# A change to a kernel

A Trainium2 kernel in raw Bass. Each change is traced through the code before it is run; then its result is given, and at the end why.

## The inputs

The reference program's inputs, by name, type and shape:

~~~text
L0_attn_hidden_states: float32 [8, 256, 512]
L0_attn_w_in: float32 [1284, 512]
L0_attn_conv_w: float32 [768, 4]
L0_attn_conv_b: float32 [768]
L0_attn_A_log: float32 [4]
L0_attn_D: float32 [4]
L0_attn_dt_bias: float32 [4]
L0_attn_w_out: float32 [512, 512]
L0_attn_ln1_w: float32 [512]
L0_attn_ln2_w: float32 [512]
L0_attn_gate_w: float32 [1792, 512]
L0_attn_up_w: float32 [1792, 512]
L0_attn_down_w: float32 [512, 1792]
L0_ffn_W_up: float32 [512, 512]
L0_ffn_gate_w: float32 [4, 512]
L0_ffn_expert_bias: float32 [4]
L0_ffn_lora_A: float32 [4, 8, 512]
L0_ffn_lora_B: float32 [4, 512, 8]
~~~

## The kernel

This version passes the check below. Parts that the changes do not touch are left out, as marked.

~~~python
from contextlib import ExitStack
import concourse.bass as bass
from concourse import mybir
F32 = mybir.dt.float32
F16 = mybir.dt.float16
BF16 = mybir.dt.bfloat16
I32 = mybir.dt.int32
ALU = mybir.AluOpType
ACT = mybir.ActivationFunctionType
AX = mybir.AxisListType
P = 128
D = 512
KB = D // P
# ... lines 14 to 16 left out
H = 4
TAPS = 4
FBLK = 14
XBC = 6
# ... lines 21 to 25 left out
AHEAD = 1
S_GU = 10
S_DOWN = S_GU + 2 * EARLY
S_MIX = S_DOWN + AHEAD
S_LATE = S_MIX + 3 * (FBLK - EARLY)
# ... lines 31 to 33 left out
def s_gate(f):
    return S_GU + 2 * f if f < EARLY else S_MIX + 3 * (f - EARLY)
def s_up(f):
    return s_gate(f) + 1
def s_down(f):
    if f < AHEAD:
        return S_DOWN + f
    return S_MIX + 3 * (f - AHEAD) + 2 if f < AHEAD + FBLK - EARLY else S_LATE + f - AHEAD - FBLK + EARLY
# ... lines 42 to 52 left out
        self.eng, self.sem, self.per = eng, sem, per
    def group(self, g):
        self.g, self.k = g, 0
    def __call__(self, ins, wait=True):
# ... lines 57 to 62 left out
def build(nc, x, w_in, w_dt, w_out, w_gate, w_up, w_down, w_lin, w_gl, lora_b, cols, rows, ln_rows, out):
    x_g = x.rearrange("(g t p) d -> g p t d", t=TILES, p=P)
    out_g = out.rearrange("(g t p) d -> g t p d", t=TILES, p=P)
    ctx = ExitStack()
    with ctx:
# ... lines 68 to 72 left out
        def sem(name):
            if name not in made:
                made[name] = ctx.enter_context(nc.semaphore(name))
            return made[name]
# ... lines 77 to 79 left out
        dt_raw = sb("dt_raw", [P, KB, H])[:]
        dt_w = sb("dt_w", [P, 2, KB, H], F16)
        gl_w = sb("gl_w", [P, 2, KB, E + E * R], F16)
        lora_1 = sb("lora_b_1", [4 * E * R, D], BF16)
        lora_2 = sb("lora_b_2", [2 * E * R, D], BF16)
        colt = sb("cols_t", [P, 30])
        conv_w, conv_b = colt[:, 0:24], colt[:, 24:30]
        lnt = sb("ln_rows_t", [P, 2, D])
        rowt = sb("rows_t", [P, 16])
        neg_a = sb("neg_a", [P, H])
        cw = sb("conv_ws", [P, XBC * TAPS])
# ... lines 91 to 100 left out
        xa = sb("xa", [P, TILES, D])
        h01 = sb("h01", [P, TILES, D])
        hn = sb("hn", [P, TILES, D])
# ... lines 104 to 121 left out
        h1b = sb("h1b", [P, TILES, D])
# ... lines 123 to 134 left out
        h3 = sb("h3", [P, TILES, D])
# ... lines 136 to 159 left out
        T_IN, T_GATE, T_UP, T_DOWN, T_LIN = range(5)
        inv_in, inv_gate, inv_up, inv_down_w, inv_lin = [iv[:, t:t + 1] for t in range(5)]
        inv_dt, inv_gl = inv_in, inv_lin
        CHAINS = [(T_IN, T_GATE), (T_GATE, T_DOWN), (T_DOWN, T_LIN + 1)]
# ... lines 164 to 168 left out
        PIECES = [(T_IN, a, a + 2) for a in range(0, 10, 2)]
        PIECES += [(t, a, b) for a, b in FS for t in (T_GATE, T_UP)]
        PIECES += [(T_DOWN, a, b) for a, b in ((0, AHEAD), (AHEAD, 5), (5, 8), (8, 11), (11, FBLK))]
        PIECES += [(T_LIN, 0, KB)]
        SOURCE = {T_IN: w_in, T_GATE: w_gate, T_UP: w_up, T_DOWN: w_down, T_LIN: w_lin}
        SLOT = {T_IN: lambda u: u, T_GATE: s_gate, T_UP: s_up, T_DOWN: s_down, T_LIN: lambda k: S_LIN + k}
        def pieces_of(t):
            return [n for n, p in enumerate(PIECES) if p[0] == t]
        def raw_of(n):
            t, a, b = PIECES[n]
            first, step = SLOT[t](a) + SHIFT, SLOT[t](a + 1) - SLOT[t](a) if b > a + 1 else 1
            return W[:, first:first + step * (b - a - 1) + 1:step]
        IN, GATE, UP, DOWN, LIN = [pieces_of(t) for t in range(5)]
        def slots(t, *us):
            return [SLOT[t](u) for u in us]
        later = {f: [(T_GATE, slots(T_GATE, f + EARLY)), (T_UP, slots(T_UP, f + EARLY)),
                     (T_DOWN, slots(T_DOWN, f + AHEAD))] for f in range(FBLK - EARLY)}
        later[FBLK - EARLY] = [(T_DOWN, slots(T_DOWN, *range(FBLK - EARLY + AHEAD, FBLK)))]
# ... lines 187 to 189 left out
        matrix_of = {SLOT[t](u): t for t, a, b in PIECES for u in range(a, b)}
        def wait_split(eng, units):
            eng.wait_ge(split, max(units) + 1)
        def gram_of(t):
            bank, at = {T_IN: (0, 0), T_GATE: (0, 1), T_UP: (1, 1), T_DOWN: (0, 2), T_LIN: (1, 2)}[t]
            return ACC[bank][:, at * P:(at + 1) * P]
        def head(g):
            return g == 0
        def bank(g, n):
            return WA[n] if head(g) else WA[[2, 0, 1][n]]
        def in_bank(b):
            return WA[[2, 0, 1][b]]
        def z_bank(g, b):
            return GU[b] if head(g) else bank(g, b)
# ... lines 204 to 209 left out
        def conv_in(g, c):
            if head(g) and c >= 2:
                return first_conv[:, c - 2]
            return in_bank(c // 2)[:, c % 2 * SEQ:(c % 2 + 1) * SEQ]
        def xw_of(g):
            return first_xw if head(g) else xw
        def ce_of(g):
            return first_ce if head(g) else ce
        def alone(g):
            return g == GROUPS - 1
        def h3t_bank(g, b):
            return GU[0] if alone(g) and b == 1 else WC
        def u_bank(g, j):
            return ACC[j] if alone(g) else WC
        split, small_split = sem("split"), sem("small_split")
# ... lines 225 to 230 stand in the diff
        def prev(g, per, k, eng, s):
            if g > 0:
                eng.wait_ge(s, g * per - per + k)
        block = ctx.enter_context(nc.Block())
        def steps(step):
            for t in range(1, GROUPS + 2):
                a, b, c = [g if 0 <= g < GROUPS else None for g in (t, t - 1, t - 2)]
                step(a, b, c)
        @block.sync
        def _(sp):
            def load_piece(n):
                t, a, b = PIECES[n]
                v = SOURCE[t][a:b]
# ... lines 244 to 260 stand in the diff
                                       rows[:, j].rearrange("p s d -> p (s d)")).then_inc(done, 16)
            def a_x(g):
                sp.wait_ge(sem("h0_ready"), g * 2)
                sp.dma_start(xa[:], x_g[g]).then_inc(x_loaded, 16)
            def a_t1(g):
                sp.wait_ge(sem("z_ps_ready"), g * 2)
                sp.wait_ge(sem("dt_ps_ready"), g)
                for j in range(TILES):
                    sp.wait_ge(sem("hn_split"), g * 2 + j - 1)
                    transposed(ht, rows_1, j, ht_loaded)
            def a_t2(g):
                prev(g - 1, FBLK, FBLK, sp, sem("gu_ready"))
                for j in range(TILES):
                    sp.wait_ge(sem("h2_split"), g * 2 + j - 1)
                    transposed(h2t[g % 2], rows_2, j, h2t_loaded)
            def c_x(g):
                if g > 0:
                    sp.wait_ge(sem("out_ready"), g * 2)
                if g == 0:
                    wait_split(sp, order)
                sp.dma_start(x1[:], x_g[g]).then_inc(xc_loaded, 16)
            def c_t3(g):
                prev(g, 2, 2, sp, sem("u_ps_ready"))
                for j in range(TILES):
                    sp.wait_ge(sem("h3_split"), g * 2 + j + 1)
                    transposed(h3t, rows_3, j, h3t_loaded)
            def c_store(g):
                for j in range(TILES):
                    sp.wait_ge(sem("out_ready"), g * 2 + j + 1)
                    sp.dma_start(out_g[g, j], h3[:, j]).then_inc(stored, 16)
            def step(a, b, c):
                following = a is not None and a + 1 < GROUPS
                if following:
                    a_x(a + 1)
                if c is not None and not alone(c):
                    c_t3(c)
                if following:
                    a_t1(a + 1)
                if a is not None:
                    a_t2(a)
                if c is not None:
# ... lines 302 to 308 stand in the diff
        @block.gpsimd
        def _(pool):
            nc.gpsimd.memset(ident[:], 0.0).then_inc(masks_made, 1)
            nc.gpsimd.memset(tri[:], 1.0).then_inc(masks_made, 1)
            nc.gpsimd.memset(below[:], 1.0).then_inc(masks_made, 1)
            nc.gpsimd.memset(ones[:], 1.0).then_inc(masks_made, 1)
            nc.gpsimd.memset(c_half[:, 0:2], -0.5).then_inc(masks_made, 1)
            nc.gpsimd.memset(c_half[:, 2:4], -1.0).then_inc(masks_made, 1)
            pool.wait_ge(masks_made, 6)
            nc.gpsimd.affine_select(out=ident[:], in_=ident[:], compare_op=ALU.not_equal, fill=1.0, base=0,
                                    pattern=[[-1, P]], channel_multiplier=1).then_inc(masks_made, 1)
# ... lines 320 to 335 left out
            def a_scan_in(g):
                pool.wait_ge(sem("a_ready"), g + 1)
                for j in range(TILES):
                    if j == 0:
                        prev(g, 3, 3, pool, sem("dec_ps_ready"))
                    nc.gpsimd.tensor_tensor(ra[:, j], tri[:].unsqueeze(1).broadcast_to([P, H, P]),
                                            a_t[:, j].unsqueeze(2).broadcast_to([P, H, P]), ALU.mult)\
                        .then_inc(sem("ra_ready"), 1)
            def a_tdt(g):
                for j in range(TILES):
                    nc.gpsimd.tensor_tensor(tdt[:, j], tri[:].unsqueeze(1).broadcast_to([P, H, P]),
                                            dts[:, 4, j].unsqueeze(2).broadcast_to([P, H, P]), ALU.mult)\
                        .then_inc(sem("tdt_ready"), 1)
            def a_xd(g):
                prev(g, 2, 2, pool, sem("o_ps_ready"))
                pool.wait_ge(sem("xbc_ready"), g * 3 + 1)
                for h in range(H):
                    nc.gpsimd.tensor_scalar(y[:, h], xbc[:, 0], rowt[:, 4 + h:5 + h], None, ALU.mult)\
                        .then_inc(sem("xd_ready"), 1)
            def a_xw(g):
# ... lines 356 to 358 left out
                nc.gpsimd.tensor_tensor(xw_of(g), tok[:, 0].unsqueeze(1).broadcast_to([P, H, P]),
                                        w0[:].unsqueeze(2).broadcast_to([P, H, P]), ALU.mult)\
                    .then_inc(sem("xw_ready"), 1)
            def a_ce(g):
                pool.wait_ge(sem("exp_ready"), g * 3 + 3)
                if head(g):
# ... lines 365 to 367 left out
            def a_rms(g):
                pool.wait_ge(sem("sumsq_ready"), g * 2 + 2)
                chain_r.group(g)
                inv_std(chain_r, ss[:, 1], ss[:, 0], 1.0 / D, EPS, sem("rms_ready"))
# ... lines 372 to 402 left out
                a_norm(0)
                a_scan_in(0)
                a_tdt(0)
                a_xd(0)
                a_xw(0)
                a_ce(0)
                a_norm(1)
                a_rms(0)
            first()
            steps(step)
        @block.scalar
# ... lines 414 to 420 stand in the diff
                eng.wait_ge(sem("small_scaled"), 1 + (t == T_LIN))
                nc.scalar.activation(w[:, 0], raw, ACT.Copy).then_inc(sem("small_hi"), 1)
            def upper_halves(units):
                for u in units:
                    t = matrix_of[u]
                    if u >= SHIFT:
                        wait_split(eng, [u - SHIFT])
                    eng.wait_ge(sem("scale_ready"), chain_of[t] + 1)
                    nc.scalar.activation(Wh[:, u, 0], W[:, u + SHIFT], ACT.Copy, scale=sv[:, t:t + 1])\
                        .then_inc(sem("hi_done"), 1)
            def prepare(f):
                for t, units in later.get(f, []):
                    upper_halves(units)
# ... lines 434 to 437 left out
                    eng.wait_ge(sem("ht_ps_ready"), b + 1)
                    nc.scalar.activation(ht[:, 0, 2 * b:2 * b + 2].rearrange("p k s -> p (k s)"),
                                         WA[b][:], ACT.Copy).then_inc(sem("ht_hi"), 1)
            def a_hi1(g):
                eng.wait_ge(sem("rstd2_a_ready"), g + 1)
                eng.wait_ge(sem("dec_ps_ready"), g * 3)
                for j in range(TILES):
                    eng.wait_ge(sem("centered"), g * 2 + j + 1)
                    nc.scalar.activation(rows_1[:, j, 0], centered[:, j], ACT.Copy, scale=s_a[:, 1, j:j + 1])\
                        .then_inc(sem("hn_hi"), 1)
            def a_conv(g, b):
                eng.wait_ge(sem("xbc_ps_ready"), g * 3 + b + 1)
                src = in_bank(b)
                if b == 0:
                    prev(g, 3, 3, eng, sem("dec_ps_ready"))
                    prev(g, 2, 2, eng, sem("att_ps_ready"))
                    prev(g, 1, 1, eng, sem("ce_ready"))
                    prev(g, 4, 4, eng, sem("xd_ready"))
                    prev(g - 1, 32, 32, eng, h2t_loaded)
                for m in range(2):
                    c = 2 * b + m
                    nc.scalar.activation(xbc[:, c], src[:, m * SEQ:(m + 1) * SEQ], ACT.Identity,
                                         bias=conv_b[:, c:c + 1],
                                         scale=cw[:, c * TAPS + TAPS - 1:c * TAPS + TAPS])\
                        .then_inc(sem("tap_ready"), 1)
                if head(g) and b > 0:
                    nc.scalar.activation(first_conv[:, 2 * b - 2:2 * b],
# ... lines 465 to 470 left out
            def a_z(g, b):
                eng.wait_ge(sem("z_ps_ready"), g * 2 + b + 1)
                prev(g, 2, 2, eng, sem("y_ready"))
                nc.scalar.activation(sz[:, 2 * b:2 * b + 2], z_bank(g, b)[:].rearrange("p (m s) -> p m s", m=2),
                                     ACT.Silu, scale=inv_in).then_inc(sem("sz_ready"), 1)
            def a_dt(g):
                eng.wait_ge(sem("dtv_ready"), g + 1)
                chain_a(nc.scalar.activation(dts[:, 1], dts[:, 0], ACT.Abs))
                chain_a(nc.scalar.activation(dts[:, 2], dts[:, 1], ACT.Exp, scale=-1.0))
                nc.scalar.activation(dts[:, 3], dts[:, 2], ACT.Ln, bias=1.0).then_inc(sem("log_ready"), 1)
            def a_tok(g):
                eng.wait_ge(sem("tok_ps_ready"), g + 1)
                prev(g, 2, 2, eng, sem("y_ps_ready"))
                nc.scalar.activation(tok[:].rearrange("p m s -> p (m s)"), bank(g, 2)[:, 0:3 * P], ACT.Copy)\
                    .then_inc(sem("tok_ready"), 1)
            def a_exp(g, n):
# ... lines 487 to 489 left out
                if n == 2 and not head(g):
# ... lines 491 to 494 left out
            def a_state(g):
                eng.wait_ge(sem("st_ps_ready"), g + 1)
                nc.scalar.activation(xw_of(g).rearrange("p h q -> p (h q)"), bank(g, 2)[:], ACT.Copy)\
                    .then_inc(sem("state_ready"), 1)
# ... lines 499 to 508 left out
            def a_t2(g):
                for b in range(2):
                    eng.wait_ge(sem("h2t_ps_ready"), b + 1)
                    nc.scalar.activation(h2t[0][:, 0, 2 * b:2 * b + 2].rearrange("p k s -> p (k s)"),
                                         WA[b][:], ACT.Copy).then_inc(sem("h2t_hi"), 1)
# ... lines 514 to 547 left out
            A_AT = {0: lambda g: (g == 1 and a_conv(g, 0), a_conv(g, 1)), 1: lambda g: (a_conv(g, 2), a_silu(g, 0)),
                    2: lambda g: (a_silu(g, 1), a_z(g, 0), a_dt(g)),
                    3: lambda g: (a_silu(g, 2), a_z(g, 1)),
                    4: lambda g: (a_tok(g), a_exp(g, 0), a_exp(g, 1)), 6: lambda g: (a_exp(g, 2), a_state(g)),
                    8: lambda g: a_sumsq(g, 0), 9: lambda g: a_sumsq(g, 1), 11: lambda g: a_hi2(g)}
            NEXT_AT = {10: lambda g: a_hi1(g), 13: lambda g: a_conv(g, 0)}
            C_AT = {4: lambda g: (c_t3(g, 0), c_t3(g, 1)) if alone(g) else c_hi3(g), 7: lambda g: c_zt(g),
                    10: lambda g: c_u(g, 0), 11: lambda g: c_u(g, 1)}
            def step(a, b, c):
                if a is not None:
                    chain_a.group(a)
                for f in range(FBLK):
# ... lines 560 to 563 left out
                        b_hi(b, f)
                    if a is not None and f in A_AT:
                        A_AT[f](a)
                    if c is not None and f in C_AT:
                        C_AT[f](c)
                    if a is not None and a + 1 < GROUPS and f in NEXT_AT:
                        NEXT_AT[f](a + 1)
                if a is not None:
                    chain_a.close()
            def first():
                chain_a.group(0)
# ... lines 575 to 587 stand in the diff
                a_exp(0, 2)
                a_silu(0, 1)
# ... lines 590 to 603 stand in the diff
        @block.vector
        def _(dve):
            setup = Chain(dve, sem("dve_setup"), 0)
            setup.group(0)
            chain_a = Chain(dve, sem("dve_a"), 17)
            chain_stats = Chain(dve, sem("dve_stats"), 3)
            chain_c = Chain(dve, sem("dve_c"), 19)
            def ln_row(n):
                if True:
                    m, r = bound[:, 6 + n:7 + n], bound[:, 8 + n:9 + n]
                    setup(nc.vector.tensor_reduce(m, lnt[:, n], AX.X, ALU.max, apply_absolute_value=True))
                    setup(nc.vector.tensor_scalar(m, m, TINY, ROOT_D / TOP, ALU.max, ALU.mult))
                    setup(nc.vector.reciprocal(r, m))
                    setup(nc.vector.tensor_single_scalar(ln_scale[:, n:n + 1].bitcast(I32), r.bitcast(I32), POW2,
                                                         ALU.bitwise_and))
                    setup(nc.vector.reciprocal(m, ln_scale[:, n:n + 1]))
                    setup(nc.vector.tensor_scalar(lnt[:, n], lnt[:, n], ln_scale[:, n:n + 1], None, ALU.mult))
            inv_ln = [bound[:, 6:7], bound[:, 7:8]]
            def prep_norms(t):
                dve.wait_ge(sem("gram_ready"), t + 1)
                setup(nc.vector.tensor_reduce(big[:, t:t + 1], gram_of(t), AX.X, ALU.max))
                if t in (T_IN, T_LIN):
                    top = small_top[:, t // T_LIN:t // T_LIN + 1]
                    setup(nc.vector.tensor_tensor(big[:, t:t + 1], big[:, t:t + 1], top, ALU.max))
            def small_max(raw, n):
                m = small_top[:, n:n + 1]
                setup(nc.vector.tensor_reduce(m, raw, AX.XY, ALU.max, apply_absolute_value=True))
                setup(nc.vector.tensor_tensor(m, m, m, ALU.mult))
            def prep_diag(c):
                t0, t1 = CHAINS[c]
                for t in range(t0, t1):
                    prep_norms(t)
                for t in range(t0, t1):
                    nc.vector.tensor_scalar(square[:, (t - t0) * P:(t - t0 + 1) * P], ident[:], big[:, t:t + 1],
                                            None, ALU.mult).then_inc(sem("diag_ready"), 1)
            def prep_scale(c):
                t0, t1 = CHAINS[c]
                m, s = big[:, t0:t1], sv[:, t0:t1]
                dve.wait_ge(sem("spread_ready"), c + 1)
                setup(nc.vector.tensor_reduce(m, WC[:, 0:(t1 - t0) * P].rearrange("p (t n) -> p t n", n=P),
                                              AX.X, ALU.max))
                setup(nc.vector.tensor_scalar(m, m, TINY_SQ, BF_SLACK, ALU.max, ALU.mult))
                setup(nc.vector.tensor_single_scalar(m.bitcast(I32), m.bitcast(I32), 24, ALU.logical_shift_right))
                setup(nc.vector.tensor_scalar(m.bitcast(I32), m.bitcast(I32), -1, EXP_TOP, ALU.mult, ALU.add))
                nc.vector.tensor_single_scalar(s.bitcast(I32), m.bitcast(I32), 23, ALU.logical_shift_left)\
                    .then_inc(sem("scale_ready"), 1)
                dve.wait_ge(sem("scale_ready"), c + 1)
            def prep_inverse(c):
                t0, t1 = CHAINS[c]
                s, r = sv[:, t0:t1], iv[:, t0:t1]
                setup(nc.vector.reciprocal(r, s))
                if c == 0:
                    setup(nc.vector.tensor_scalar(r, r, inv_ln[0], None, ALU.mult))
                    setup(nc.vector.tensor_scalar(cw[:], conv_w, inv_in, None, ALU.mult))
                    dve.wait_ge(sem("exp_a_log"), 1)
                    setup(nc.vector.tensor_scalar(neg_a[:], neg_a[:], -1.0, None, ALU.mult))
                if c == 1:
                    setup(nc.vector.tensor_scalar(r, r, inv_ln[1], None, ALU.mult))
                    setup(nc.vector.tensor_scalar(act_scale, inv_gate, inv_up, 2.0 ** 45, ALU.mult, ALU.mult))
                    setup(nc.vector.reciprocal(act_scale, act_scale))
                    setup(nc.vector.tensor_scalar(up_to_act, act_scale, inv_up, None, ALU.mult))
                if c == 2:
                    setup(nc.vector.tensor_scalar(inv_lin, inv_lin, 1.0 / ACT_SCALE, None, ALU.mult))
                    setup(nc.vector.reciprocal(inv_down, act_scale))
                    setup(nc.vector.tensor_scalar(inv_down, inv_down, inv_down_w, None, ALU.mult))
            def prep_small(t, part):
                raw, w, n = (dt_raw, dt_w, 0) if t == T_IN else (gl_raw, gl_w, 1)
                if part == 0:
                    nc.vector.tensor_scalar(raw, raw, sv[:, t:t + 1], None, ALU.mult)\
                        .then_inc(sem("small_scaled"), 1)
                else:
                    dve.wait_ge(sem("small_hi"), 1 + n)
                    nc.vector.tensor_tensor(w[:, 1], raw, w[:, 0], ALU.subtract).then_inc(small_split, 1)
            def prep_lora():
                n = E * R
                setup(nc.vector.tensor_copy(lora_1[:], lora_raw))
                setup(nc.vector.tensor_tensor(lora_rest, lora_raw, lora_1[:], ALU.subtract))
                setup(nc.vector.tensor_copy(lora_2[0:n], lora_rest[0:n]))
                setup(nc.vector.tensor_tensor(lora_2[0:n], lora_rest[0:n], lora_2[0:n], ALU.subtract))
                setup(nc.vector.tensor_copy(lora_2[n:2 * n], lora_raw[n:2 * n]))
# ... lines 684 to 686 left out
            def lower_halves(units):
                for u in units:
                    t = matrix_of[u]
                    dve.wait_ge(sem("hi_done"), u + 1)
                    nc.vector.scalar_tensor_tensor(Wh[:, u, 1], W[:, u + SHIFT], sv[:, t:t + 1], Wh[:, u, 0],
                                                   ALU.mult, ALU.subtract).then_inc(split, 1)
            def prepare(f):
                for t, units in later.get(f, []):
                    lower_halves(units)
                if f == 12:
                    prep_small(T_LIN, 0)
                    prep_small(T_LIN, 1)
# ... lines 699 to 705 left out
            def a_stats(g):
                dve.wait_ge(x_loaded, g * 16 + 16)
                prev(g, 1, 1, dve, sem("rstd_a_ready"))
                chain_stats.group(g)
                stats(chain_stats, xa, stats_a, mv_a, sem("stats_a_ready"))
            def first_norm():
                dve.wait_ge(sem("stats_a_ready"), 1)
                for j in range(TILES):
                    nc.vector.scalar_tensor_tensor(hn[:, j], xa[:, j], mv_a[:, j, 0:1], lnt[:, 0],
# ... lines 715 to 720 left out
            def a_center(g):
                dve.wait_ge(sem("stats_a_ready"), g + 1)
                for j in range(TILES):
                    nc.vector.scalar_tensor_tensor(centered[:, j], xa[:, j], mv_a[:, j, 0:1], lnt[:, 0],
                                                   ALU.subtract, ALU.mult).then_inc(sem("centered"), 1)
            def a_h0(g):
                dve.wait_ge(sem("rstd_a_ready"), g + 1)
                prev(g, 1, 1, dve, sem("h1b_ready"))
                for j in range(TILES):
                    nc.vector.tensor_scalar(h01[:, j], xa[:, j], mv_a[:, j, 0:1], s_a[:, 0, j:j + 1],
                                            ALU.subtract, ALU.mult).then_inc(sem("h0_ready"), 1)
# ... lines 732 to 737 left out
            def a_lo1(g):
                for j in range(TILES):
                    dve.wait_ge(sem("hn_hi"), g * 2 + j - 1)
                    nc.vector.scalar_tensor_tensor(rows_1[:, j, 1], centered[:, j], s_a[:, 1, j:j + 1], rows_1[:, j, 0],
                                                   ALU.mult, ALU.subtract).then_inc(sem("hn_split"), 1)
            def a_conv(g, b):
                dve.wait_ge(sem("tap_ready"), g * XBC + 2 * b + 2)
                if head(g) and b > 0:
                    dve.wait_ge(sem("conv_in_ready"), b)
                for k in range(TAPS - 1):
                    late = TAPS - 1 - k
                    for m in range(2):
                        c = 2 * b + m
                        ins = nc.vector.scalar_tensor_tensor(
                            xbc[:, c, late:], conv_in(g, c)[:, 0:SEQ - late], cw[:, c * TAPS + k:c * TAPS + k + 1],
# ... lines 753 to 761 left out
            def a_dtv(g):
                dve.wait_ge(sem("dt_ps_ready"), g + 1)
                nc.vector.scalar_tensor_tensor(
                    dts[:, 0], WC[:, 0:TILES * H].rearrange("p (t h) -> p t h", h=H), inv_dt,
                    rowt[:, 8:12].unsqueeze(1).broadcast_to([P, TILES, H]), ALU.mult, ALU.add)\
                    .then_inc(sem("dtv_ready"), 1)
            def a_dt(g):
# ... lines 769 to 780 left out
                nc.vector.tensor_tensor(a_t[:], dts[:, 4], neg_a[:].unsqueeze(1).broadcast_to([P, TILES, H]),
# ... lines 782 to 797 left out
            def a_y(g, j):
                dve.wait_ge(sem("y_ps_ready"), g * 2 + j + 1)
                dve.wait_ge(sem("xd_ready"), g * 4 + 4)
                dve.wait_ge(sem("sz_ready"), g * 2 + 2)
                q = slice(j * P, j * P + P)
                chain_a(nc.vector.tensor_tensor(y[:, :, q], bank(g, j)[:].rearrange("p (h q) -> p h q", h=H),
                                                y[:, :, q], ALU.add))
                nc.vector.tensor_tensor(y[:, :, q], y[:, :, q], sz[:, :, q], ALU.mult)\
                    .then_inc(sem("y_ready"), 1)
            def a_h1(g, j):
                dve.wait_ge(sem("o_ps_ready"), g * 2 + j + 1)
                nc.vector.tensor_tensor(h01[:, j], o_bank(g, j)[:], h01[:, j], ALU.add)\
                    .then_inc(sem("h1_ready"), 1)
            def first_h2(j):
                dve.wait_ge(sem("rms_ready"), 1)
                nc.vector.scalar_tensor_tensor(hn[:, j], h01[:, j], ss[:, 1, j:j + 1], lnt[:, 1],
                                               ALU.mult, ALU.mult).then_inc(sem("h2_ready"), 1)
            def a_weight(g):
                dve.wait_ge(sem("sumsq_ready"), g * 2 + 2)
                for j in range(TILES):
                    dve.wait_ge(sem("h1_ready"), g * 2 + j + 1)
                    nc.vector.tensor_tensor(hn[:, j], h01[:, j], lnt[:, 1], ALU.mult)\
# ... lines 820 to 825 left out
            def a_t2(g):
                for b in range(2):
                    dve.wait_ge(sem("h2t_hi"), b + 1)
                    nc.vector.tensor_tensor(h2t[0][:, 1, 2 * b:2 * b + 2].rearrange("p k s -> p (k s)"), WA[b][:],
                                            h2t[0][:, 0, 2 * b:2 * b + 2].rearrange("p k s -> p (k s)"),
                                            ALU.subtract).then_inc(sem("h2t_ready"), 1)
# ... lines 832 to 882 left out
            def c_route(g):
                dve.wait_ge(sem("lg_ps_ready"), g + 1)
                src = WC[:, 0:TILES * (E + E * R)].rearrange("p (t n) -> p t n", t=TILES)
                chain_c(nc.vector.scalar_tensor_tensor(
                    lg[:], src[:, :, 0:E], inv_gl, rowt[:, 12:16].unsqueeze(1).broadcast_to([P, TILES, E]),
# ... lines 888 to 890 left out
                chain_c(nc.vector.tensor_tensor(eq[:], lg[:], mx[:].unsqueeze(2).broadcast_to([P, TILES, E]),
# ... lines 892 to 906 left out
                hv = hot[:].rearrange("p t e -> p (t e)").unsqueeze(2).broadcast_to([P, TILES * E, R])
                chain_c(nc.vector.tensor_tensor(zv, zv, hv, ALU.mult))
                def copies(t, n):
                    return t.unsqueeze(2).broadcast_to([P, TILES, n, E * R])
# ... lines 911 to 924 left out
            A_AT = {0: lambda g: a_conv(g, 0), 1: lambda g: (a_conv(g, 1), a_dtv(g)),
                    2: lambda g: (a_conv(g, 2), a_dt(g)), 3: lambda g: a_h0(g),
                    5: lambda g: (a_dec(g, 0), a_dec(g, 1), a_att(g, 0)), 6: lambda g: a_att(g, 1),
                    7: lambda g: (a_y(g, 0), a_y(g, 1)), 8: lambda g: a_h1(g, 0),
                    9: lambda g: a_h1(g, 1), 10: lambda g: a_weight(g), 11: lambda g: a_lo2(g)}
            NEXT_AT = {8: lambda g: a_stats(g), 9: lambda g: a_center(g), 10: lambda g: a_lo1(g)}
# ... lines 931 to 939 left out
            def step(a, b, c):
# ... lines 941 to 944 left out
                for f in range(FBLK):
# ... lines 946 to 950 left out
                    if a is not None and f in A_AT:
                        A_AT[f](a)
                    if c is not None and f in C_AT:
                        C_AT[f](c)
                    if a is not None and a + 1 < GROUPS and f in NEXT_AT:
                        NEXT_AT[f](a + 1)
                if a is not None:
                    chain_a.close()
                if b is not None:
                    b_mlp(b)
                if c is not None:
                    chain_c.close()
            def first():
# ... lines 964 to 1014 stand in the diff
        @block.tensor
        def _(pe):
            def mm(dst, left, right, start, stop):
                return nc.tensor.matmul(dst, left, right, start=start, stop=stop)
            PAIRS = [(0, 0), (0, 1), (1, 0)]
            def split_product(dst, lefts, rights, start=True, stop=True):
                todo = [(lf[a], rt[b]) for lf, rt in zip(lefts, rights) for a, b in PAIRS]
                for n, (lf, rt) in enumerate(todo):
                    last = mm(dst, lf, rt, start and n == 0, stop and n == len(todo) - 1)
                return last
# ... lines 1025 to 1035 left out
            def gram(n):
                t, a, b = PIECES[n]
                pe.wait_ge(s_piece[n], 16)
                for u in range(a, b):
                    for k in range(KB):
                        v = upper(W[:, SLOT[t](u) + SHIFT])[:, k * P:(k + 1) * P]
                        last = mm(gram_of(t), v, v, n == pieces_of(t)[0] and u == a and k == 0,
                                  n == pieces_of(t)[-1] and u == b - 1 and k == KB - 1)
                if n == pieces_of(t)[-1]:
                    last.then_inc(sem("gram_ready"), 1)
            def spread(c):
                t0, t1 = CHAINS[c]
                pe.wait_ge(sem("diag_ready"), t1)
                mm(WC[:, 0:(t1 - t0) * P], ones[:], square[:, 0:(t1 - t0) * P], True, True)\
                    .then_inc(sem("spread_ready"), 1)
# ... lines 1051 to 1061 left out
            def a_in(g, b):
                if head(g):
                    pe.wait_ge(sem("ht_ready"), 2)
                else:
                    pe.wait_ge(ht_loaded, g * 32)
                prev(g, 2, 2, pe, sem("h1_ready"))
                channels(g, (2 * b, 2 * b + 1), in_bank(b), sem("xbc_ps_ready"))
            def a_dt(g):
                if head(g):
                    pe.wait_ge(sem("ht_ready"), 2)
                    pe.wait_ge(small_split, 1)
                else:
                    pe.wait_ge(ht_loaded, g * 32)
                    prev(g - 2, 2, 2, pe, sem("u_ready"))
                for j in range(TILES):
                    last = split_product(WC[:, j * H:(j + 1) * H], [tokens(ht, k, j) for k in range(KB)],
                                         [[dt_w[:, s, k] for s in range(2)] for k in range(KB)])
                last.then_inc(sem("dt_ps_ready"), 1)
            def a_z(g, b):
                if not head(g):
                    pe.wait_ge(sem("conv_ready"), g * XBC + 2 * b + 2)
                channels(g, (6 + 2 * b, 7 + 2 * b), z_bank(g, b), sem("z_ps_ready"))
            def a_tok(g):
                pe.wait_ge(sem("xbc_ready"), g * 3 + 1)
                pe.wait_ge(sem("conv_ready"), g * XBC + (2 if head(g) else XBC))
                for n, (c, j) in enumerate([(0, 0), (0, 1), (1, 0)]):
                    last = nc.tensor.transpose(bank(g, 2)[:, n * P:(n + 1) * P], xbc[:, c, j * P:(j + 1) * P], ident[:])
                last.then_inc(sem("tok_ps_ready"), 1)
            def flat(t):
                return t.rearrange("p h q -> p (h q)")
            def a_dec(g, n):
                if n < TILES:
                    if head(g):
# ... lines 1095 to 1111 left out
            def a_state(g):
                pe.wait_ge(sem("attw_ready"), g * 2 + 1)
                pe.wait_ge(sem("xw_ready"), g + 1)
                mm(bank(g, 2)[:], tok[:, 2], flat(xw_of(g)), True, True).then_inc(sem("st_ps_ready"), 1)
            def a_y(g, j):
                if j == 0:
                    if head(g):
                        pe.wait_ge(sem("attw_ready"), 1)
                    pe.wait_ge(sem("exp_ready"), g * 3 + 3)
                    mm(bank(g, 0)[:], tok[:, 0], flat(dec[:, 0]), True, True).then_inc(sem("y_ps_ready"), 1)
                else:
                    pe.wait_ge(sem("attw_ready"), g * 2 + 2)
                    pe.wait_ge(sem("state_ready"), g + 1)
                    pe.wait_ge(sem("ce_ready"), g + 1)
                    mm(bank(g, 1)[:], tok[:, 1], flat(dec[:, 1]), True, False)
                    for h in range(H):
                        last = mm(bank(g, 1)[:, h * P:(h + 1) * P], xw_of(g)[:, h], ce_of(g)[:, h], False, h == H - 1)
                    last.then_inc(sem("y_ps_ready"), 1)
# ... lines 1130 to 1136 left out
            def a_t2(g):
                pe.wait_ge(sem("h2_ready"), 2)
                for b in range(2):
                    transposed(hn, WA[b], b, sem("h2t_ps_ready"))
# ... lines 1141 to 1210 left out
            def c_lora(g, j):
                mm(u_bank(g, j)[:], zt_1[:, j * P:(j + 1) * P], lora_1[:], False, False)
                mm(u_bank(g, j)[:], zt_2[:, j * P:(j + 1) * P], lora_2[:], False, True)\
                    .then_inc(sem("u_ps_ready"), 1)
            def c_u(g, j):
                if alone(g):
                    pe.wait_ge(sem("zt_ready"), g * 2 + 2)
                elif j == 0:
                    pe.wait_ge(sem("zt_ready"), g * 2 + 2)
                    c_linear(g, j)
                else:
# ... lines 1222 to 1228 stand in the diff
            NEXT_AT = {13: lambda g: a_in(g, 0)}
            C_AT = {4: lambda g: alone(g) and (c_t3(g, 0), c_t3(g, 1)), 6: lambda g: c_logits(g),
                    7: lambda g: c_zt(g), 10: lambda g: c_u(g, 0), 11: lambda g: c_u(g, 1)}
            def step(a, b, c):
                for f in range(FBLK):
                    if c == 0 and f == 4:
                        wait_split(pe, range(S_LIN, UNITS))
                        pe.wait_ge(small_split, 2)
                        pe.wait_ge(sem("lora_split"), 2)
                    if b is not None:
                        b_gu(b, f)
                        if f:
                            b_down(b, f - 1)
                    if a is not None and f in A_AT:
                        A_AT[f](a)
                    if c is not None and f in C_AT:
                        C_AT[f](c)
                    if a is not None and a + 1 < GROUPS and f in NEXT_AT:
                        NEXT_AT[f](a + 1)
                if b is not None:
                    b_down(b, FBLK - 1)
            def grams(*ns):
                for n in ns:
                    gram(n)
            def first():
                pe.wait_ge(masks_made, 9)
                grams(*IN[0:3])
# ... lines 1256 to 1287 stand in the diff
def slot(f):
    return f % RING
def last_in_slot(f):
    return max(b for b in range(FBLK) if slot(b) == slot(f))
_OUT = (2048, 512)
def kernel(**inputs):
    import numpy as np
    import concourse.bacc as bacc
    from concourse.bass_utils import run_bass_kernel_spmd
    a = {n.replace("L0_", ""): np.asarray(v) for n, v in inputs.items()}
    def by_output(w, blocks):
# ... lines 1299 to 1301 left out
    gl = np.concatenate([a["ffn_gate_w"], a["ffn_lora_A"].reshape(E * R, D)])
    arrays = {
        "x": a["attn_hidden_states"].reshape(-1, D),
        "w_in": by_output(np.concatenate([xbc_rows, z_rows]), XBC + H),
        "w_dt": dt_rows.T.reshape(KB, P, H).transpose(1, 0, 2),
        "w_out": a["attn_w_out"].T.reshape(KB, P, D),
        "w_gate": by_output(a["attn_gate_w"], FBLK),
        "w_up": by_output(a["attn_up_w"], FBLK),
        "w_down": a["attn_down_w"].T.reshape(FBLK, P, D),
        "w_lin": a["ffn_W_up"].T.reshape(KB, P, D),
        "w_gl": gl.T.reshape(KB, P, E + E * R).transpose(1, 0, 2),
        "lora_b": np.tile(a["ffn_lora_B"].transpose(0, 2, 1).reshape(E * R, D), (4, 1)),
        "cols": np.concatenate([a["attn_conv_w"].reshape(XBC, P, TAPS).transpose(1, 0, 2).reshape(P, -1),
                                a["attn_conv_b"].reshape(XBC, P).T], axis=1),
        "rows": np.concatenate([a["attn_A_log"], a["attn_D"], a["attn_dt_bias"],
                                a["ffn_expert_bias"]])[None, :],
        "ln_rows": np.concatenate([a["attn_ln1_w"], a["attn_ln2_w"]])[None, :],
# ... lines 1319 to 1327 left out
~~~

## The check

Each version is built for the chip and then run in the instruction-level simulator with its race detector on. The run must end, and the outputs must be finite and agree with the reference within bounds. A version can fail by a data race, a semaphore race, a deadlock, NaN or inf, wrong values, a read of memory that it has not written, or a refusal by the build. The simulator fills memory that was never written with NaN and refuses most reads of bytes that still belong to an earlier tile. The race detector takes semaphore waits and drains, with what follows from them, as order. Queue order serves between TensorE's matmuls and transposes, except in the row-tile case below; on another engine it does not order a compute instruction's write after an earlier compute instruction's read, whatever the distance. It also counts as data races, when nothing orders them, two engines on one PSUM bank and 32-partition quadrant, reads included; two matmuls from different row tiles of one tiling mode into one bank and quadrant; and two Pool instructions in which different Q7 cores both read or both write the same 16 partitions, the cores being counted from each operand's start partition. A wait on an engine's compute instruction covers its earlier compute instructions. Most reads of SBUF or PSUM bytes last written under another tensor's name are refused, padding included.

## Change 1, to the kernel above

~~~diff
--- before.py
+++ after.py
@@ -225,6 +225,7 @@
         s_piece = [sem(f"piece{n}_loaded") for n in range(len(PIECES))]
         wo_loaded = sem("wo_loaded")
         small_loaded, lora_loaded = sem("small_loaded"), sem("lora_loaded")
+        ln_loaded, dt_loaded = sem("ln_loaded"), sem("dt_loaded")
         x_loaded, xc_loaded, stored = sem("x_loaded"), sem("xc_loaded"), sem("stored")
         ht_loaded, h2t_loaded, h3t_loaded = sem("ht_loaded"), sem("h2t_loaded"), sem("h3t_loaded")
         masks_made = sem("masks_made")
@@ -244,17 +245,21 @@
                 v = v.rearrange("u p k n -> p u (k n)") if len(v.shape) == 4 else v.rearrange("u p n -> p u n")
                 sp.dma_start(raw_of(n), v).then_inc(s_piece[n], 16)
             sp.dma_start(xa[:], x_g[0]).then_inc(x_loaded, 16)
-            sp.dma_start(lnt[:].rearrange("p t d -> p (t d)"), ln_rows.broadcast_to([P, 2 * D]))\
-                .then_inc(small_loaded, 16)
+            sp.dma_start(lnt[:, 0], ln_rows[:, 0:D].broadcast_to([P, D])).then_inc(ln_loaded, 16)
+            sp.dma_start(dt_raw, w_dt).then_inc(dt_loaded, 16)
+            for n in IN:
+                load_piece(n)
+            sp.dma_start(rowt[:], rows.broadcast_to([P, 16])).then_inc(small_loaded, 16)
             sp.dma_start(colt[:], cols).then_inc(small_loaded, 16)
-            sp.dma_start(rowt[:], rows.broadcast_to([P, 16])).then_inc(small_loaded, 16)
-            sp.dma_start(dt_raw, w_dt).then_inc(small_loaded, 16)
-            for n in range(pieces_of(T_DOWN)[0]):
+            sp.dma_start(lnt[:, 1], ln_rows[:, D:2 * D].broadcast_to([P, D])).then_inc(small_loaded, 16)
+            for n in range(GATE[0], DOWN[0]):
                 load_piece(n)
+            sp.wait_ge(sem("h0_ready"), 2)
+            sp.dma_start(xa[:], x_g[1]).then_inc(x_loaded, 16)
             sp.dma_start(wo[:], w_out.rearrange("k p n -> p k n")).then_inc(wo_loaded, 16)
             sp.dma_start(gl_raw, w_gl).then_inc(lora_loaded, 16)
             sp.dma_start(lora_raw, lora_b).then_inc(lora_loaded, 16)
-            for n in range(pieces_of(T_DOWN)[0], len(PIECES)):
+            for n in range(DOWN[0], len(PIECES)):
                 load_piece(n)
             def transposed(dst, rows, j, done):
                 sp.dma_start_transpose(dst[:, :, :, j * P:(j + 1) * P].rearrange("p s k q -> p (s k) q"),
@@ -302,7 +307,6 @@
                     c_store(c)
                 if b is not None:
                     c_x(b)
-            a_x(1)
             a_t1(1)
             steps(step)
             sp.wait_ge(stored, 16 * TILES * GROUPS)
@@ -414,7 +418,7 @@
         def _(eng):
             chain_a = Chain(eng, sem("act_a"), 2)
             def prep_a():
-                eng.wait_ge(small_loaded, 64)
+                eng.wait_ge(small_loaded, 48)
                 nc.scalar.activation(neg_a[:], rowt[:, 0:4], ACT.Exp).then_inc(sem("exp_a_log"), 1)
             def small_hi(t):
                 raw, w = (dt_raw, dt_w) if t == T_IN else (gl_raw, gl_w)
@@ -575,13 +579,14 @@
                 prep_a()
                 a_t1(0)
                 small_hi(T_IN)
-                upper_halves(range(0, 9))
+                upper_halves(range(0, 6))
                 a_conv(0, 0)
-                upper_halves([9])
+                upper_halves(range(6, 8))
                 a_dt(0)
+                a_conv(0, 1)
                 a_silu(0, 0)
-                a_conv(0, 1)
                 a_conv(0, 2)
+                upper_halves(range(8, S_GU))
                 a_tok(0)
                 a_exp(0, 0)
                 a_exp(0, 1)
@@ -590,14 +595,14 @@
                 a_silu(0, 2)
                 a_z(0, 0)
                 a_z(0, 1)
+                a_state(0)
                 upper_halves(range(S_GU, S_GU + 4))
-                a_state(0)
-                upper_halves(range(S_GU + 4, S_GU + 7))
                 a_sumsq(0, 0)
+                a_hi1(1)
                 a_sumsq(0, 1)
-                upper_halves(range(S_GU + 7, S_MIX))
+                upper_halves(range(S_GU + 4, S_GU + 6))
                 a_t2(0)
-                a_hi1(1)
+                upper_halves(range(S_GU + 6, S_MIX))
                 chain_a.close()
             first()
             steps(step)
@@ -964,51 +969,56 @@
                 dve.wait_ge(masks_made, 9)
                 chain_a.group(0)
                 a_stats(0)
-                dve.wait_ge(small_loaded, 64)
+                dve.wait_ge(ln_loaded, 16)
                 ln_row(0)
                 first_norm()
+                dve.wait_ge(dt_loaded, 16)
                 small_max(dt_raw, 0)
-                ln_row(1)
+                a_h0(0)
+                prep_diag(0)
                 a_t1(0)
-                prep_diag(0)
                 prep_scale(0)
                 prep_small(T_IN, 0)
+                lower_halves(range(0, 2))
+                prep_small(T_IN, 1)
+                lower_halves(range(2, 4))
+                dve.wait_ge(small_loaded, 48)
                 prep_inverse(0)
-                prep_small(T_IN, 1)
-                lower_halves(range(0, 8))
+                lower_halves(range(4, 6))
                 a_dtv(0)
                 a_conv(0, 0)
+                lower_halves(range(6, 8))
                 a_dt(0)
+                a_conv(0, 1)
+                a_conv(0, 2)
                 lower_halves(range(8, S_GU))
-                a_conv(0, 1)
-                prep_diag(1)
-                a_conv(0, 2)
-                prep_scale(1)
                 a_dec(0, 0)
                 a_dec(0, 1)
                 a_att(0, 0)
                 a_att(0, 1)
+                prep_diag(1)
+                a_y(0, 0)
+                prep_scale(1)
+                a_y(0, 1)
                 lower_halves(range(S_GU, S_GU + 2))
-                a_y(0, 0)
-                a_h0(0)
-                lower_halves(range(S_GU + 2, S_GU + 4))
-                a_y(0, 1)
                 a_stats(1)
+                a_center(1)
+                a_h1(0, 0)
+                ln_row(1)
                 prep_inverse(1)
-                lower_halves(range(S_GU + 4, S_GU + 6))
-                a_h1(0, 0)
-                a_center(1)
+                lower_halves(range(S_GU + 2, S_GU + 3))
+                a_h1(0, 1)
+                a_lo1(1)
+                lower_halves(range(S_GU + 3, S_GU + 4))
+                first_h2(0)
+                first_h2(1)
                 dve.wait_ge(lora_loaded, 32)
                 small_max(gl_raw, 1)
                 prep_diag(2)
-                a_h1(0, 1)
+                a_t2(0)
                 prep_scale(2)
                 prep_inverse(2)
-                first_h2(0)
-                first_h2(1)
-                a_t2(0)
-                lower_halves(range(S_GU + 6, S_MIX))
-                a_lo1(1)
+                lower_halves(range(S_GU + 4, S_MIX))
                 chain_a.close()
             first()
             steps(step)
@@ -1222,7 +1232,7 @@
                     pe.wait_ge(sem("u_ready"), g * 2 + 1)
                     c_linear(g, j)
                 c_lora(g, j)
-            A_AT = {0: lambda g: (g == 1 and a_in(g, 0), a_in(g, 1)), 1: lambda g: (a_in(g, 2), a_dt(g)), 2: lambda g: a_z(g, 0),
+            A_AT = {0: lambda g: a_in(g, 1), 1: lambda g: (a_in(g, 2), a_dt(g)), 2: lambda g: a_z(g, 0),
                     3: lambda g: a_z(g, 1), 4: lambda g: (a_tok(g), a_dec(g, 0), a_dec(g, 1)),
                     5: lambda g: (a_att(g, 0), a_dec(g, 2)), 6: lambda g: (a_att(g, 1), a_state(g)),
                     7: lambda g: (a_y(g, 0), a_y(g, 1)), 8: lambda g: a_o(g, 0), 9: lambda g: a_o(g, 1)}
@@ -1256,32 +1266,33 @@
                 a_t1(0)
                 grams(*IN[3:])
                 spread(0)
+                a_in(0, 0)
                 a_dt(0)
-                a_in(0, 0)
                 a_in(0, 1)
                 grams(GATE[0], UP[0])
                 a_in(0, 2)
+                a_z(0, 0)
                 grams(GATE[1], UP[1])
-                a_z(0, 0)
-                a_tok(0)
-                grams(GATE[2], UP[2], GATE[3], UP[3])
                 a_dec(0, 0)
                 a_dec(0, 1)
+                a_tok(0)
+                grams(GATE[2], UP[2])
                 a_dec(0, 2)
-                spread(1)
                 a_z(0, 1)
                 a_att(0, 0)
                 a_att(0, 1)
-                grams(*DOWN)
+                grams(GATE[3], UP[3])
                 a_y(0, 0)
                 a_state(0)
+                spread(1)
                 a_y(0, 1)
-                grams(*LIN)
                 pe.wait_ge(wo_loaded, 16)
                 a_o(0, 0)
                 a_o(0, 1)
+                grams(*DOWN, *LIN)
+                a_in(1, 0)
+                a_t2(0)
                 spread(2)
-                a_t2(0)
             first()
             steps(step)
 RING = 4
~~~

### Trace

1. Hunks, in order.
- Semaphores `ln_loaded` and `dt_loaded` are added.
- SP: `lnt` is loaded in two halves. `lnt[:,0]` goes on `ln_loaded` and `dt_raw` on `dt_loaded`. `rowt`, `colt` and `lnt[:,1]` go on `small_loaded`, total 48. The `xa` load of group 1 moves ahead of `wo`, and `a_x(1)` is removed.
- ACT: `prep_a` waits for 48. `upper_halves` is regrouped as 0-5, 6-7, 8-9, 10-13, 14-15 and the rest. `a_conv(0,1)` and `a_hi1(1)` move earlier.
- DVE: the order of `first` is rewritten. `lower_halves(0,2)`, `prep_small(T_IN,1)` and `lower_halves(2,4)` now precede `prep_inverse(0)`, and `a_h0(0)`, `a_center(1)` and `a_lo1(1)` move earlier.
- PE: step `A_AT[0]` loses `a_in(1,0)`, which moves into `first`. `a_in(0,0)` precedes `a_dt(0)`, and the grams, spreads, `a_dec` and `a_o` are reordered.

2. Load counts. `small_loaded` now receives rowt + colt + lnt[:,1] = 48, and both waits say 48. `ln_row(0)` reads `lnt[:,0]` after `ln_loaded` 16, and `small_max(dt_raw,0)` follows `dt_loaded` 16. `ln_row(1)` reads `lnt[:,1]` behind the DVE wait for 48. Each of these semaphores is waited for at its full total, so completion order among the DMAs does not matter.

3. Is `xa` overwritten too early? SP has `sp.wait_ge(sem("h0_ready"), 2)` before `x_g[1]`. The printed group 0 readers are `a_stats(0)`, `first_norm` and `a_h0(0)`, all on DVE, and the wait on the last of them covers the others. `a_stats(1)` waits `x_loaded` 32, which also orders its write of `mv_a` after those reads. The removed `a_x(1)` waited for the same value, 2.

4. Gram banks. IN, GATE and DOWN use ACC[0], while UP and LIN use ACC[1]. DVE reads IN in `prep_diag(0)`. PE starts GATE only after `spread(0)`, which waits `diag_ready` 1. `prep_diag(1)` reads GATE after `gram_ready` 2 while PE may write UP[3], which is the other bank. `grams(*DOWN, *LIN)` follows `spread(1)`, which waits `diag_ready` 3. DOWN is read at `gram_ready` 4 while LIN fills ACC[1], so no two engines meet in one bank.

5. Can the early `a_in(1,0)` on PE block for ever? It needs `ht_loaded` 32 and `h1_ready` 2. SP `a_t1(1)` needs `z_ps_ready` 2, `dt_ps_ready` 1 and `hn_split` 1, then 2. `hn_split` comes from DVE `a_lo1(1)`, which needs `hn_hi` from ACT `a_hi1(1)`. ACT reaches that after `a_sumsq(0,0)`, with `dec_ps_ready` 3 already posted earlier in the PE queue. `a_h1(0,1)` needs `a_o(0,1)`, also earlier on PE. There is no cycle. It writes WA[2], whose state copy was read before `state_ready` 1 and whose last reader, DVE's `a_h1(0,0)`, is covered by PE's wait for `h1_ready` 2. ACT's `a_conv(1,0)` waits `xbc_ps_ready` 4, the fourth increment.

6. What value can SHIFT have? Its line is left out, but the passing version bounds it. There ACT ran `upper_halves([9])` before `a_dt(0)`, and unit 9 waits `split` >= 10-SHIFT. DVE ran `lower_halves(range(0, 8))`, then `a_dtv`, `a_conv(0,0)`, `a_dt(0)`, and only then lower(8). DVE `a_dt` consumes ACT's log output (its wait is in left-out lines, but `log_ready` exists for it). With SHIFT = 1, unit 9 would need `split` 9, so ACT would wait for lower(8), which sits behind ACT's own `a_dt`. The passing version would then deadlock, so SHIFT >= 2.

7. Half-splitting order with SHIFT >= 2. In the tightest case, SHIFT = 2, upper(5) needs `split` 4, upper(7) needs 6 and upper(9) needs 8. Upper(13) needs 12, which is lower(11), placed before `a_stats(1)`. Upper(15) needs 14, which is lower(13), placed before `first_h2`. Upper(16) needs lower(14), placed after DVE `a_t2(0)`, and ACT issued its own `a_t2(0)` earlier. None of these close a cycle.

8. Which readers depended on `prep_inverse(0)` coming before the halves? It writes `cw` with `setup(nc.vector.tensor_scalar(cw[:], conv_w, inv_in, None, ALU.mult))`. ACT's first reader is `a_conv(0,0)`, with `scale=cw[:, c * TAPS + TAPS - 1:c * TAPS + TAPS]`. Its waits for g = 0 are `xbc_ps_ready` >= 1 alone, because every `prev` is empty at g = 0.

9. Before the change, `xbc_ps_ready` 1 came from PE `a_in(0,0)`, behind `a_dt(0)`, which waits `small_split` 1. DVE posted that in `prep_small(T_IN,1)`, after `prep_inverse(0)`. All of `lower_halves(0..7)` also followed it. Either path put the `cw` write before the ACT read.

10. After the change, DVE issues lower 0,1, then `prep_small(T_IN,1)`, then lower 2,3, then `dve.wait_ge(small_loaded, 48)`, then `prep_inverse(0)`. PE `a_in(0,0)` precedes `a_dt(0)` and takes channels 0 and 1. It waits `ht_ready` 2 and, in the left-out `channels`, presumably `split` 2 for units 0 and 1. Even `small_split` 1 would not help now, since it too is posted before `prep_inverse(0)`.

11. Does ACT's own queue supply the order? The last wait before `a_conv(0,0)` is in `upper_halves(range(0, 6))`. Unit 5 waits `split` >= 6-SHIFT, at most 4. The fourth increment is lower(3), issued before `prep_inverse(0)`. `scale_ready` 1, `small_scaled` 1 and `small_loaded` 48 all lack any dependence on the `cw` write. `exp_a_log` runs from ACT to DVE, the wrong direction. Nothing orders DVE's write of `cw` against ACT's read. The Trainium skill's overview states that engines are parallel and that unsynchronised access to the same memory is a hazard.

12. Could the same gap reach others? DVE's own `a_conv(0,0)` follows the setup chain. ACT `a_z` reads `inv_in` much later, after `z_ps_ready`, which rests on the units 6,7 split, so it is ordered. ACT `a_conv(0,1)` follows `a_dt(0)`, which waits `dtv_ready`, posted after `prep_inverse(0)`, so it is ordered too. Only the first conv activation is exposed.

13. Weighing. No deadlock was found, and load counts and banks hold. The unordered pair on `cw` (DVE write, ACT read in `a_conv(0,0)`) exists on every schedule unless the left-out `channels` waits for more units than it uses. Should the read come first, it would find bytes not yet written. The forecast is a data race on `cw`.

Verdict before the run: it fails with a data race (chance of passing: 12 in 100).

### Result

The version failed with a data race.

~~~text
RaceCondition: Single-core race (core 0)
READ(conv_ws) without proper synchronization with prior op WRITE(conv_ws) which is DVE instruction #37, but this READ is only synchronized with DVE instructions through #31.
Prior Instruction I-2095 : DVE TensorScalarPtr wait:S[dve_setup]>=16 out=[dt.float32@conv_ws_set:[[24, 128], [1, 24]]] in=[dt.float32@cols_t_set:[[30, 128], [1, 24]], dt.float32@scale_inv_set:[[5, 128], [1, 1]]] op0=AluOpType.mult reverse0=False op1=AluOpType.bypass reverse1=False apply_transpose=False is_tensor_scalar_addr=False is_scalar_tensor_tensor=False is_tensor_tensor_scan=False negate_second_output=False  update:S[dve_setup]++1
Current Instruction I-642 : ACT Activation wait:S[xbc_ps_ready]>=1 out=[dt.float32@xbc_set:[[1536, 128], [1, 256]]] in=[dt.float32@wa2_set:[[512, 128], [1, 256]], dt.float32@cols_t_set+24:[[30, 128], [1, 1]], dt.float32@conv_ws_set+3:[[24, 128], [1, 1]], 0] func=ActivationFunctionType.Identity  update:S[tap_ready]++1
~~~

## Trying a fix

Steps 8 to 11 found this: `conv_ws` is `cw`, write #37 is DVE, unordered with ACT's read in `a_conv(0, 0)`; #31 is likely `lower_halves` unit 1. Hoisting `prep_inverse(0)` above unit 0 makes existing `split` waits cover it, without another semaphore.

~~~diff
--- before.py
+++ after.py
@@ -980,9 +980,9 @@
                 prep_scale(0)
                 prep_small(T_IN, 0)
+                dve.wait_ge(small_loaded, 48)
+                prep_inverse(0)
                 lower_halves(range(0, 2))
                 prep_small(T_IN, 1)
                 lower_halves(range(2, 4))
-                dve.wait_ge(small_loaded, 48)
-                prep_inverse(0)
                 lower_halves(range(4, 6))
                 a_dtv(0)
~~~

The `cw` write now precedes the DVE instruction the read is already synchronized with. No new cycle arises: unit 0 already waits for ACT's `hi_done`, behind `prep_a`, which waits for `small_loaded` 48 and posts `exp_a_log`. Setup counts keep their order. The main risk is a second fault hidden later in the rewritten `first`, such as the early `a_dec` or `a_hi1(1)`, whose waits or buffers are partly left out. Chance of passing: 72 in 100.

The patched version passed the check.

The pass confirms that with `prep_inverse(0)` ahead of `lower_halves(range(0, 2))` the `cw` write is ordered before ACT's reads; the patched version was not run on a chip. This cures the fault, but gives up releasing units 0 to 3 and `small_split` before the inverse. That `split` carries the order rests on left-out lines (`SHIFT`, `channels`). A dedicated semaphore on the `cw` write, awaited in ACT's `a_conv(0, 0)`, is another place to mend.

## Why change 1 failed

The deciding rule is the check's: between engines only semaphore waits and drains, with what follows from them, are order. The overview page of the Trainium skill agrees that unsynchronised access to one memory is a real hazard. Before the change, `small_split` 1, awaited by PE ahead of `a_in(0, 0)`, protected these reads, and so would any wait for `split`, since every lower half then followed `prep_inverse(0)`. On a chip ACT could read `cw` before it is written; this was not run. The DVE wait for `small_loaded` 48 gives no order here, and neither does the same wait that ACT passes in `prep_a` before these reads.

The trace in hindsight. Steps 8 to 11 decided it, and the message bears out step 11.

The last sentence of step 12 is too narrow: `a_conv(0, 0)` issues two activations, for c = 0 and c = 1, and neither had a wait that reached the `cw` write, so both were exposed.

Step 10 presumed the waits inside the left-out `channels`; the failing run settles that they did not reach the `cw` write. Step 6 inferred SHIFT >= 2 through the left-out waits of DVE `a_dt`, and step 12 leaned on left-out lines for `a_z`. The patched version moves only the wait for `small_loaded` and `prep_inverse(0)`, so its pass supports the findings of no deadlock and no bank conflict in steps 4, 5 and 7.

To carry over. When a write is moved behind instructions that post semaphores, list every other engine's reader of what it writes and check that each still has a wait reaching the write. The old order may have come only through semaphores posted for other data, as `small_split` and `split` are here for `cw`.
